# A change to a kernel

A Trainium2 kernel in raw Bass. Each change is traced through the code before it is run; then its result is given, and at the end why.

## The inputs

From the reference program:

~~~python
kernel_name = 'mk_macaron_d1_jaxref_r4_c71fda'
_drawn_inputs = setup_inputs
def setup_inputs(seed: int=0):
    np.random.seed(seed)
    _w = jnp.asarray
    def _L0_attn_setup():
        import jax, jax.numpy as jnp
        import numpy as np
        D_MODEL = 256
        key = jax.random.key(seed)
        kx, kq, kk, kv, ko = jax.random.split(key, 5)
        s = 1.0 / np.sqrt(D_MODEL)
        return {'x': jax.random.normal(kx, (4, 1024, D_MODEL), dtype=jnp.float32), 'W_q': jax.random.normal(kq, (D_MODEL, D_MODEL), dtype=jnp.float32) * s, 'W_k': jax.random.normal(kk, (D_MODEL, D_MODEL), dtype=jnp.float32) * s, 'W_v': jax.random.normal(kv, (D_MODEL, D_MODEL), dtype=jnp.float32) * s, 'W_o': jax.random.normal(ko, (D_MODEL, D_MODEL), dtype=jnp.float32) * s}
    _L0_attn_in = _L0_attn_setup()
    def _L0_ffn_setup():
        import jax, jax.numpy as jnp
        import numpy as np
        B, S, H, FF, E = (4, 1024, 256, 1024, 8)
        EPS = 1e-05
        key = jax.random.key(seed)
        ks = jax.random.split(key, 8)
        std = 0.02
        return {'x': jax.random.normal(ks[0], (B, S, H), jnp.float32), 'norm_weight': jnp.ones((H,), jnp.float32), 'router_w': jax.random.normal(ks[1], (E, H), jnp.float32) * std, 'router_b': jnp.zeros((E,), jnp.float32), 'fc1_w': jax.random.normal(ks[2], (E, FF, H), jnp.float32) * std, 'fc1_b': jnp.zeros((E, FF), jnp.float32), 'fc2_w': jax.random.normal(ks[3], (E, H, FF), jnp.float32) * std, 'fc2_b': jnp.zeros((E, H), jnp.float32)}
    _L0_ffn_in = _L0_ffn_setup()
    _d = {'L0_attn_x': _L0_attn_in['x'], 'L0_attn_W_q': _L0_attn_in['W_q'], 'L0_attn_W_k': _L0_attn_in['W_k'], 'L0_attn_W_v': _L0_attn_in['W_v'], 'L0_attn_W_o': _L0_attn_in['W_o'], 'L0_ffn_norm_weight': _L0_ffn_in['norm_weight'], 'L0_ffn_router_w': _L0_ffn_in['router_w'], 'L0_ffn_router_b': _L0_ffn_in['router_b'], 'L0_ffn_fc1_w': _L0_ffn_in['fc1_w'], 'L0_ffn_fc1_b': _L0_ffn_in['fc1_b'], 'L0_ffn_fc2_w': _L0_ffn_in['fc2_w'], 'L0_ffn_fc2_b': _L0_ffn_in['fc2_b']}
    _x0 = _d['L0_attn_x']
    _d['L0_attn_x'] = jax.random.normal(jax.random.fold_in(jax.random.key(seed), 1), (32, 512, 256), dtype=_x0.dtype)
    del _x0
    return _d
def setup_inputs(seed=0):
    import zlib
    import numpy as np
    out = dict(_drawn_inputs(seed))
    spreads = {'L0_ffn_norm_weight': (1.0, 0.2),
     'L0_ffn_router_b': (0.0, 0.525),
     'L0_ffn_fc1_b': (0.0, 0.276),
     'L0_ffn_fc2_b': (0.0, 0.1)}
    factors = {}
    for name, (base, spread) in spreads.items():
        noise = np.random.default_rng([zlib.crc32(name.encode()), seed]).standard_normal(out[name].shape)
        drawn = base * np.exp(spread * noise) if base else spread * noise
        out[name] = jnp.asarray(drawn.astype(out[name].dtype))
    for name, factor in factors.items():
        out[name] = (out[name] * factor).astype(out[name].dtype)
    return out
~~~

## The kernel

This version passes the check below. Parts that the changes do not touch are left out, as marked.

~~~python
from contextlib import ExitStack
import concourse.bass as bass
from concourse import mybir
from concourse.alu_op_type import AluOpType as ALU
F32 = mybir.dt.float32
F16 = mybir.dt.float16
BF16 = mybir.dt.bfloat16
I32 = mybir.dt.int32
U32 = mybir.dt.uint32
U8 = mybir.dt.uint8
ACT = mybir.ActivationFunctionType
AX = mybir.AxisListType
class Steps:
    def __init__(self, engine, sem):
        self.engine, self.sem, self.n = engine, sem, 0
# ... lines 16 to 20 left out
    def link(self, instruction):
        self.done(instruction)
        self.sync()
def repeat(engine, steps, body, count, last=None, once=None):
    start = steps.n
    body(0)
    per = steps.n - start
    if once:
        once()
        start = steps.n - per
    end = count - 1 if last else count
    with engine.Fori(1, end) as i:
        steps.n = i * per + start
        body(i)
    steps.n = start + end * per
    if last:
        last(end)
def wait(engine, sem, value):
    if not isinstance(value, int) or value > 0:
        engine.wait_ge(sem, value)
def macaron(nc, x, wq, wk, wv, wo_t, norm_w, router_t, router_b, fc1_t, fc1_b, fc2_t, fc2_b, out):
    P = 128
    B, S, D = x.shape
    T = B * S
    NE, _, FF = fc1_t.shape
    CAP = T // NE
    NT = T // P
    KD = D // P
    KF = FF // P
    TG = S // P
    NG = T // S
    NC = CAP // S
    SLOTS = CAP // P
    FC1 = (2, 3, 7)
    EPS = 1e-5
    WS = 64.0
    HS = 16.0
    YS = WS * HS
    SCORE = 1.0 / (D ** 0.5 * WS)
    BITS = 30
    ROUNDS = ((BITS - 16) // 2, 4, 4)
# ... lines 62 to 64 left out
    HF = 4
# ... lines 66 to 74 left out
    gate_d = nc.dram_tensor("gate_d", [NE * T, 1], F32).ap()
# ... lines 76 to 78 left out
    with ctx:
        def sb(name, shape, dt, stack=ctx):
            return stack.enter_context(nc.sbuf_tensor(name, shape, dt))
        def sem(name):
            return ctx.enter_context(nc.semaphore(name))
# ... lines 84 to 87 left out
        ones_h = sb("ones_h", [P, P], F16)
        before = sb("before", [P, P], F32)
        apart = sb("apart", [P, P], I32)
        same_expert = sb("same_expert", [P, P], F32)
        iota_i = sb("iota_i", [P, P], I32)
        slot_row = sb("slot_row", [P, SLOTS * P], F16)
        slot_id = sb("slot_id", [P, SLOTS], F32)
        first_row = sb("first_row", [P, NE, 1], F32)
        tile_at = sb("tile_at", [P, NE], F32)
        one_two_three = sb("one_two_three", [P, 3], F32)
        part_i = sb("part_i", [P, 1], I32)
        minus_half = sb("minus_half", [P, 2, TG], F32)
        eps = sb("eps", [P, 2, TG], F32)
        minus_one = sb("minus_one", [P, 2, TG], F32)
        pick0 = sb("pick0", [P, 1], F32)
        pick1 = sb("pick1", [P, 1], F32)
        nw = sb("nw", [P, KD], F32)
# ... lines 105 to 111 stand in the diff
        rw_h = sb("rw_h", [P, KD, NE], F16)
        rw_l = sb("rw_l", [P, KD, NE], F16)
        g_h = sb("g_h", [P, KD, D], F16)
        g_l = sb("g_l", [P, KD, D], F16)
        m_h = sb("m_h", [P, KD, D], F16)
        m_l = sb("m_l", [P, KD, D], F16)
# ... lines 118 to 120 left out
        nt = sb("nt", [P, 7, RING, TG], F32)
        zs = sb("zs", [P, RING, TG], F32)
        zb = sb("zb", [P, RING, TG], F32)
        ffn = ExitStack()
# ... lines 125 to 137 stand in the diff
        counts = sb("counts", [P, NE, P], F16, ffn)
        counts_now = sb("counts_now", [P, P], F16, ffn)
        first = sb("first", [P, NE, 1], F32, ffn)
        last_of = sb("last_of", [P, NE, 1], F32, ffn)
        tile_of = sb("tile_of", [P, SLOTS * P], F16, ffn)
        below = sb("below", [P, SLOTS * P], F16, ffn)
# ... lines 144 to 154 stand in the diff
        xt_l = sb("xt_l", [P, 2, KD, S], F16, shared)
        hf = sb("hf", [P, HF, S], F32, shared)
        hid_h = sb("hid_h", [P, 2, KF, S], F16, shared)
        hid_l = sb("hid_l", [P, 2, KF, S], F16, shared)
        ys = sb("ys", [P, 2, TG, D], F32, shared)
# ... lines 160 to 170 left out
        thr = sb("thr", [P, 1], I32, rout)
        cand = sb("cand", [P, 3], I32, rout)
# ... lines 173 to 211 left out
        ps = [ctx.enter_context(nc.psum_tensor(f"ps{i}", [P, 2, 512], F32)) for i in range(4)]
        def bank(i):
            return ps[i // 2][:, i % 2, :]
# ... lines 215 to 223 left out
        s_tp, s_th, s_tl = sem("s_tp"), sem("s_th"), sem("s_tl")
        s_lg, s_lge = sem("s_lg"), sem("s_lge")
        s_copy = sem("s_copy")
        s_passed = [sem("s_passed0"), sem("s_passed1")]
# ... lines 228 to 234 stand in the diff
        s_w1h, s_w1, s_w2h, s_w2 = sem("s_w1h"), sem("s_w1"), sem("s_w2h"), sem("s_w2")
        s_xe = [sem("s_xe0"), sem("s_xe1")]
        s_sc = [sem("s_sc0"), sem("s_sc1")]
        s_xt, s_xth, s_xtl = sem("s_xt"), sem("s_xth"), sem("s_xtl")
# ... lines 239 to 245 stand in the diff
        s_u, s_uh, s_ul = sem("s_u"), sem("s_uh"), sem("s_ul")
        s_v, s_vh, s_vl = sem("s_v"), sem("s_vh"), sem("s_vl")
        s_z2t, s_z2h, s_z2l = sem("s_z2t"), sem("s_z2h"), sem("s_z2l")
        s_aux, s_trp = sem("s_aux"), sem("s_trp")
# ... lines 250 to 252 left out
        def turns(engine, turn, steps=None):
# ... lines 254 to 266 left out
        def flat(t):
            return t.rearrange("p a b -> p (a b)")
# ... lines 269 to 274 left out
        def _(sp):
            steps = Steps(sp, None)
            for dst, src in ((nw[:, :], norm_w), (rb[:, :], router_b.rearrange("(a e) -> a e", a=1).broadcast_to([P, NE])),
                             (b1[:, :, :], fc1_b),
                             (rw[:, :, :], router_t.rearrange("(k p) e -> p k e", p=P))):
                sp.dma_start(dst, src).then_inc(s_small, 16)
            def attention_weights():
                for dst, src in ((wst[:, 0], wq.rearrange("(k p) e -> p k e", p=P)),
# ... lines 283 to 285 left out
                    sp.dma_start(dst, src).then_inc(s_wst, 16)
            def scan_turns(i):
                for u in range(WIDE):
                    g = WIDE * i + u
                    wait(sp, s_z, g - WIDE + 1)
                    sp.dma_start(xin[:, u], group(xf, g)).then_inc(s_in[u], 16)
                    if on(g - LEAD):
                        z_out(g - LEAD, (u - LEAD) % 2)
            def z_out(g, v):
                sp.wait_ge(s_z, g + 1)
                sp.dma_start(group(z_d, g), zz[:, v]).then_inc(s_zst[v], 16)
            repeat(sp, steps, scan_turns, NG // WIDE, once=attention_weights)
            for g in range(NG - LEAD, NG):
                z_out(g, g % 2)
            sp.dma_start(x1_d.rearrange("(a b) d -> a (b d)", b=8), xf.rearrange("(a b) d -> a (b d)", b=8)).then_inc(s_copy, 16)
            for u in range(2):
# ... lines 302 to 318 stand in the diff
                if on(c):
                    wait(sp, s_x2, TG * (c - RING + 1))
                    sp.dma_start(xin[:, u], group(x1_d, c)).then_inc(s_in[u], 16)
                if on(c - 3):
                    v = (u - 3) % 2
                    sp.wait_ge(s_x2, TG * (c - 2))
                    sp.dma_start(group(outf, c - 3), x2[:, v]).then_inc(s_x2st[v], 16)
                if on(c - 4):
                    sp.wait_ge(s_z2, c - 3)
                    sp.dma_start(group(z_d, c - 4), z2[:, u % 2]).then_inc(s_zst[u % 2], 16)
            turns(sp, att_turn)
            for u in range(2):
                sp.wait_ge(s_x2st[u], 16 * (NG // 2))
                sp.wait_ge(s_zst[u], 16 * NG)
            stage_end(sp, 3)
            ffn_loads(1)
            stage_end(sp, 4)
        @block.gpsimd
        def _(pool):
# ... lines 338 to 368 left out
            def row_factors(at, n):
# ... lines 370 to 378 left out
                steps.link(pool.tensor_tensor(zs[:, at:at + n, :], r, r2, ALU.mult))
                return pool.tensor_tensor(zb[:, at:at + n, :], minus_m, zs[:, at:at + n, :], ALU.mult)
# ... lines 381 to 385 left out
            repeat(pool, steps, scan_turns, NG // WIDE)
            stage_end(pool, 1)
            def gate_sums(layer):
                pool.wait_ge(s_mask, layer + 1)
                steps.link(pool.tensor_tensor(gate[:, :, :], mask[:, :, :], p_r[:, :, :], ALU.mult))
                steps.link(pool.tensor_tensor(gsum[:, :, :], gate[:, 0:NE // 2, :], gate[:, NE // 2:NE, :], ALU.add))
                n = NE // 4
                while n > 1:
                    steps.link(pool.tensor_tensor(gsum[:, 0:n, :], gsum[:, 0:n, :], gsum[:, n:2 * n, :], ALU.add))
                    n //= 2
                pool.tensor_tensor(gsum[:, 0, :], gsum[:, 0, :], gsum[:, 1, :], ALU.add).then_inc(s_gsum, 1)
            def gates(layer):
# ... lines 398 to 450 stand in the diff
            ffn_rows(0, z_d, x1_d)
            stage_end(pool, 2)
            def att_turn(c, u):
                if on(c):
# ... lines 455 to 468 left out
        def _(act):
            steps = Steps(act, s_act)
            def copy(dst, src, **kw):
                return act.activation(dst, src, ACT.Copy, **kw)
# ... lines 473 to 477 left out
            copy(nbias[:, 0:1], nws[:, 0:1]).then_inc(s_split, 1)
# ... lines 479 to 484 left out
            def th(g, u):
                for k in range(KD):
# ... lines 487 to 489 left out
                    copy(zt_h[:, u, k, :], ps[u][:, k, :]).then_inc(s_th, 1)
# ... lines 491 to 504 left out
            repeat(act, steps, scan_turns, NG // WIDE, once=attention_weights)
            th(NG - 1, (NG - 1) % 2)
            stage_end(act, 1)
            def route(layer):
# ... lines 509 to 511 left out
                octets = flat(ps[1][:, :, :]).bitcast(U8).rearrange("p (n four) -> p n four", four=4)
                for k in range(2):
                    last = copy(byte[:, k, :], octets[:, :, 1 - k])
                last.then_inc(s_bytes, 1)
                act.wait_ge(s_pt, 2 * layer + 2)
                copy(flat(p_r[:, :, :]), flat(ps[0][:, :, :])).then_inc(s_prr, 1)
                act.wait_ge(s_above, layer + 1)
                for e in range(NE):
# ... lines 520 to 596 stand in the diff
            def hi_halves(ready, n, dst, done, b=4):
                for k in range(KD):
                    act.wait_ge(ready, KD * n + (k + 1))
                    copy(dst[:, k * S:(k + 1) * S], bank(b + k)).then_inc(done, 1)
            def pth(a, q):
                act.wait_ge(s_ptp, TG * a + (q + 1))
                wait(act, s_o, TG * a + (q - 1))
                copy(pt_h[:, q % 2, 0:P * (q + 1)], bank(6 + q % 2)[:, 0:P * (q + 1)]).then_inc(s_pth, 1)
            def att_turn(c, u):
                f, a, r = c - 1, c - 2, c - 3
                if on(a):
                    for q in range(TG):
# ... lines 609 to 612 left out
                        act.activation(pr[:, q, 0:P * (q + 1)], bank(q)[:, 0:P * (q + 1)], ACT.Exp,
                                       bias=nbias[:, q:q + 1], scale=SCORE, accum_out=rsum[:, u % 2, q:q + 1]).then_inc(s_prob, 1)
# ... lines 615 to 645 left out
        def _(dve):
# ... lines 647 to 669 left out
            def tl(g, u):
                for k in range(KD):
                    dve.wait_ge(s_th, KD * g + (k + 1))
                    dve.tensor_tensor(zt_l[:, u, k, :], ps[u][:, k, :], zt_h[:, u, k, :], ALU.subtract).then_inc(s_tl, 1)
            def group_logits(g, b, earlier=0):
                dve.wait_ge(s_lg, g + (earlier + 1))
                dve.scalar_tensor_tensor(logits[:, bass.ds(g * TG, TG), :], bank(b)[:, 0:TG * NE].rearrange("p (t e) -> p t e", t=TG), 1.0 / WS,
                                         rb[:, :].unsqueeze(1).broadcast_to([P, TG, NE]), ALU.mult, ALU.add).then_inc(s_lge, 1)
# ... lines 678 to 697 left out
            def route(layer):
# ... lines 699 to 704 left out
                dve.tensor_tensor(by_tile, by_tile, over_e(mx), ALU.subtract).then_inc(s_route, 1)
# ... lines 706 to 708 left out
                dve.tensor_tensor(by_tile, by_tile, over_e(inv), ALU.mult).then_inc(s_route, 1)
# ... lines 710 to 715 left out
                for part in range(3):
# ... lines 717 to 724 left out
                    for i in range(ROUNDS[part]):
# ... lines 726 to 729 left out
                        final = i == ROUNDS[part] - 1
# ... lines 731 to 757 left out
                dve.tensor_scalar(thr_m[:, :], ones[:, :], thr[:, :].bitcast(F32), None, ALU.mult).then_inc(s_route, 1)
# ... lines 759 to 767 left out
                dve.tensor_tensor(n_equal, scan[:, :, P - 1], prev, ALU.subtract).then_inc(s_aux, 1)
# ... lines 769 to 774 left out
                dve.tensor_tensor(mask[:, :, :], scan2[:, :, :], above[:, :, :], ALU.add).then_inc(s_mask, 1)
# ... lines 776 to 778 left out
                dve.tensor_tensor(n_mask, scan[:, :, P - 1], prev, ALU.subtract).then_inc(s_aux, 1)
# ... lines 780 to 785 left out
            def gate_scale(layer):
# ... lines 787 to 789 left out
                dve.tensor_scalar(ginv[:, :], ginv[:, :], 0.5 / YS, None, ALU.mult).then_inc(s_ginv, 1)
            def wait_tr(layer, k):
                dve.wait_ge(s_trp, 3 * layer + k + 1)
            def tiles(e, E):
                wait(dve, s_pick, NC * E)
                steps.done(dve.tensor_copy(counts_now[:, :], counts[:, e, :]))
                steps.done(dve.tensor_scalar(tile_of[:, :], slot_row[:, :], first[:, e, :], None, ALU.is_ge))
                link(dve.tensor_scalar(below[:, :], slot_row[:, :], last_of[:, e, :], None, ALU.is_lt))
                dve.tensor_tensor(tile_of[:, :], tile_of[:, :], below[:, :], ALU.mult).then_inc(s_tiles, 1)
            def count_slots(E, q):
                dve.wait_ge(s_pick, NC * E + q + 1)
                for j in range(SLOTS // NC):
                    k = q * (SLOTS // NC) + j
                    steps.done(dve.tensor_scalar(seen[:, j, 0:P - 1], bank(6)[:, j * P:j * P + P - 1], slot_id[:, k:k + 1], 0.0,
                                                 ALU.is_le, ALU.add, accum_out=found[:, k:k + 1]))
                steps.sync()
                part = slice(q * (SLOTS // NC), (q + 1) * (SLOTS // NC))
                dve.tensor_tensor(tok_f[:, part], found[:, part], bank(6).rearrange("p (j n) -> p j n", n=P)[:, :, P - 1],
# ... lines 808 to 898 stand in the diff
            def lo_halves(ready, n, dst, hi, done, b=4):
                for k in range(KD):
                    dve.wait_ge(ready, KD * n + (k + 1))
                    cols = slice(k * S, (k + 1) * S)
                    dve.tensor_tensor(dst[:, cols], bank(b + k), hi[:, cols], ALU.subtract).then_inc(done, 1)
            def ptl(a, q):
                dve.wait_ge(s_pth, TG * a + (q + 1))
                dve.tensor_tensor(pt_l[:, q % 2, 0:P * (q + 1)], bank(6 + q % 2)[:, 0:P * (q + 1)],
                                  pt_h[:, q % 2, 0:P * (q + 1)], ALU.subtract).then_inc(s_ptl, 1)
            def residual(a, q, v, ring):
                if q == 0:
# ... lines 910 to 912 left out
                    link(dve.tensor_scalar(rinv[:, :], rsum[:, v, :], WS, None, ALU.mult))
                    link(dve.reciprocal(rinv[:, :], rinv[:, :]))
                dve.wait_ge(s_o, TG * a + (q + 1))
                dve.scalar_tensor_tensor(x2[:, v, q, :], bank(q)[:, 0:D], rinv[:, q:q + 1], xin[:, ring, q, :],
                                         ALU.mult, ALU.add).then_inc(s_x2, 1)
            def att_turn(c, u):
                f, a, r, v, ring = c - 1, c - 2, c - 3, u % 2, (u - 2) % RING
                def biases(q):
# ... lines 921 to 924 left out
                    dve.tensor_scalar(nbias[:, q:q + 1], nmax[:, q:q + 1], SCORE, None, ALU.mult).then_inc(s_max, 1)
# ... lines 926 to 963 left out
        def _(pe):
            def split3(dst, lhs, rhs, first=True, last=True):
                (lh, ll), (rh, rl) = lhs, rhs
                pe.matmul(dst, lh, rh, start=first, stop=False)
                pe.matmul(dst, lh, rl, start=False, stop=False)
                return pe.matmul(dst, ll, rh, start=False, stop=last)
# ... lines 970 to 978 left out
            def transposes(dst, src, done, free):
                for k in range(KD):
                    free(k)
                    for t in range(TG):
                        last = pe.transpose(dst[:, k, t * P:(t + 1) * P], src[:, t, k * P:(k + 1) * P], ident[:, :])
                    last.then_inc(done, 1)
# ... lines 985 to 992 left out
            def tz(g, v):
                pe.wait_ge(s_z, g + 1)
                transposes(ps[v], zz[:, v], s_tp, lambda k: wait(pe, s_tl, KD * (g - 2) + (k + 1)))
# ... lines 996 to 1011 left out
            def route(layer):
                pe.wait_ge(s_route, 3 * layer + 2)
                for b in range(NT // PER):
                    last = pe.transpose(ps[1][:, b // 4, (b % 4) * P:(b % 4 + 1) * P], logits[:, b * PER:(b + 1) * PER, :].rearrange("p t e -> p (t e)"), ident[:, :])
                last.then_inc(s_pt, 1)
                for e in range(NE):
                    last = pe.transpose(ps[0][:, e // 4, (e % 4) * P:(e % 4 + 1) * P], logits[:, :, e], ident[:, :])
                last.then_inc(s_pt, 1)
                for i in range(SEARCH):
                    pe.wait_ge(s_cnt, SEARCH * layer + i + 1)
                    pe.matmul(bank(4)[:, 0:3], same_expert[:, :], count[:, :], start=True, stop=True).then_inc(s_tot, 1)
                pe.wait_ge(s_route, 3 * layer + 3)
                pe.transpose(bank(5)[:, 0:P], thr_m[:, :], ident[:, :]).then_inc(s_trp, 1)
                pe.wait_ge(s_aux, 2 * layer + 1)
                pe.wait_ge(s_nabove, layer + 1)
                pe.matmul(bank(5)[:, P:P + NE], ones[:, :], per_expert[:, ABOVE, :], start=True, stop=True)
                pe.matmul(bank(5)[:, P + NE:P + 2 * NE], before[:, :], per_expert[:, EQUAL, :], start=True, stop=True).then_inc(s_trp, 1)
# ... lines 1029 to 1063 stand in the diff
                    wait(pe, s_seen, NC * E + q)
                    for j in range(SLOTS // NC):
# ... lines 1066 to 1103 stand in the diff
            def scores(a, v, q):
                if q == 0:
                    pe.wait_ge(s_ul, KD * (a + 1))
                wait(pe, s_x2, TG * (a - 1) + q + 1)
                if q < KD:
                    wait(pe, s_z2l, KD * (a - 2) + (q + 1))
                dst = bank(q)[:, 0:P * (q + 1)]
                for k in range(KD):
                    cols = slice(q * P, (q + 1) * P)
                    split3(dst, (u_h[:, k, cols], u_l[:, k, cols]),
                           (zt_h[:, v, k, 0:P * (q + 1)], zt_l[:, v, k, 0:P * (q + 1)]), k == 0, False)
                pe.matmul(bank(q)[:, P * q:P * (q + 1)], ident_b[:, :], causal[:, :], start=False, stop=True).then_inc(s_s, 1)
            def pt(a, q):
# ... lines 1117 to 1120 left out
                for k in range(q + 1):
                    last = pe.transpose(bank(6 + q % 2)[:, k * P:(k + 1) * P], pr[:, q, k * P:(k + 1) * P], ident[:, :])
                last.then_inc(s_ptp, 1)
            def values(a, q):
# ... lines 1125 to 1127 left out
                for k in range(q + 1):
                    cols = slice(k * P, (k + 1) * P)
# ... lines 1130 to 1132 left out
            def att_turn(c, u):
# ... lines 1134 to 1170 left out
                if on(f):
                    for h in range(2):
                        pe.wait_ge(s_ul, KD * f + (h + 1))
                        for t in (2 * h, 2 * h + 1):
                            for k in range(KD):
                                cols = slice(t * P, (t + 1) * P)
# ... lines 1177 to 1212 left out
~~~

## The check

Each version is built for the chip and then run in the instruction-level simulator with its race detector on. The run must end, and the outputs must be finite and agree with the reference within bounds. A version can fail by a data race, a semaphore race, a deadlock, NaN or inf, wrong values, a read of memory that it has not written, or a refusal by the build. The simulator fills memory that was never written with NaN and refuses most reads of bytes that still belong to an earlier tile. The race detector takes semaphore waits and drains, with what follows from them, as order. Queue order serves between TensorE's matmuls and transposes, except in the row-tile case below; on another engine it does not order a compute instruction's write after an earlier compute instruction's read, whatever the distance. It also counts as data races, when nothing orders them, two engines on one PSUM bank and 32-partition quadrant, reads included; two matmuls from different row tiles of one tiling mode into one bank and quadrant; and two Pool instructions in which different Q7 cores both read or both write the same 16 partitions, the cores being counted from each operand's start partition. A wait on an engine's compute instruction covers its earlier compute instructions. Most reads of SBUF or PSUM bytes last written under another tensor's name are refused, padding included.

## Change 1, to the kernel above

~~~diff
--- before.py
+++ after.py
@@ -105,7 +105,6 @@
         nws = sb("nws", [P, KD], F32)
         rb = sb("rb", [P, NE], F32)
         b1 = sb("b1", [P, NE, KF], F32)
-        b1_now = sb("b1_now", [P, KF], F32)
         warm = sb("warm", [P, 1], F32)
         rw = sb("rw", [P, KD, NE], F32)
         rws = sb("rws", [P, KD, NE], F32)
@@ -125,13 +124,13 @@
         w1_st = sb("w1_st", [P, KD, FF], F32, ffn)
         w2_st = sb("w2_st", [P, KF, D], F32, ffn)
         b2_st = sb("b2_st", [P, D], F32, ffn)
-        w1_h = sb("w1_h", [P, KD, FF], F16, ffn)
-        w1_l = sb("w1_l", [P, KD, FF], F16, ffn)
-        w2_h = sb("w2_h", [P, KF, D], F16, ffn)
-        w2_l = sb("w2_l", [P, KF, D], F16, ffn)
+        w1_h = sb("w1_h", [P, 2, KD, FF], F16, ffn)
+        w1_l = sb("w1_l", [P, 2, KD, FF], F16, ffn)
+        w2_h = sb("w2_h", [P, 2, KF, D], F16, ffn)
+        w2_l = sb("w2_l", [P, 2, KF, D], F16, ffn)
         b2_h = sb("b2_h", [P, D], F16, ffn)
         b2_l = sb("b2_l", [P, D], F16, ffn)
-        b2_r = sb("b2_r", [P, D], F16, ffn)
+        b2_r = sb("b2_r", [P, 2, D], F16, ffn)
         gate = sb("gate", [P, NE, P], F32, ffn)
         gsum = sb("gsum", [P, NE // 2, P], F32, ffn)
         ginv = sb("ginv", [P, P], F32, ffn)
@@ -144,11 +143,9 @@
         seen = sb("seen", [P, NC, P], F16, ffn)
         found = sb("found", [P, SLOTS], F32, ffn)
         tok_f = sb("tok_f", [P, SLOTS], F32, ffn)
-        at_next = sb("at_next", [P, SLOTS], I32, ffn)
-        w_next = sb("w_next", [P, SLOTS], F32, ffn)
-        w_now = sb("w_now", [P, SLOTS], F32, ffn)
-        tok_next = sb("tok_next", [P, SLOTS], I32, ffn)
-        tok_now = sb("tok_now", [P, SLOTS], I32, ffn)
+        tok = sb("tok", [P, 2, SLOTS], I32, ffn)
+        gate_at = sb("gate_at", [P, 2, SLOTS], I32, ffn)
+        weight = sb("weight", [P, 2, SLOTS], F32, ffn)
         shared = ExitStack()
         xe = sb("xe", [P, 2, TG, D], F32, shared)
         xt_h = sb("xt_h", [P, 2, KD, S], F16, shared)
@@ -228,7 +225,8 @@
         s_top = sem("s_top")
         s_above, s_nabove = sem("s_above"), sem("s_nabove")
         s_mask, s_gsum, s_ginv = sem("s_mask"), sem("s_gsum"), sem("s_ginv")
-        s_gate, s_gate_d, s_weight = sem("s_gate"), sem("s_gate_d"), sem("s_weight")
+        s_gate, s_gate_d = sem("s_gate"), sem("s_gate_d")
+        s_weight = [sem("s_weight0"), sem("s_weight1")]
         s_bytes = sem("s_bytes")
         s_exp, s_pt, s_route, s_prr, s_cnt, s_tot = (sem(n) for n in ("s_exp", "s_pt", "s_route", "s_prr", "s_cnt", "s_tot"))
         s_w1d, s_w2d, s_b2d = sem("s_w1d"), sem("s_w2d"), sem("s_b2d")
@@ -239,7 +237,7 @@
         s_h, s_gelu, s_hh, s_hl = sem("s_h"), sem("s_gelu"), sem("s_hh"), sem("s_hl")
         s_y, s_ys = sem("s_y"), sem("s_ys")
         s_tiles, s_pick, s_seen = sem("s_tiles"), sem("s_pick"), sem("s_seen")
-        s_idx, s_now = sem("s_idx"), sem("s_now")
+        s_idx, s_b2 = sem("s_idx"), sem("s_b2")
         s_s, s_max, s_prob = sem("s_s"), sem("s_max"), sem("s_prob")
         s_ptp, s_pth, s_ptl = sem("s_ptp"), sem("s_pth"), sem("s_ptl")
         s_o, s_x2 = sem("s_o"), sem("s_x2")
@@ -302,17 +300,17 @@
                 sp.wait_ge(s_zst[u], 16 * (NG // 2))
             stage_end(sp, 1)
             def ffn_loads(layer):
-                def load(e):
+                for e in range(NE):
                     E = e + layer * NE
-                    wait(sp, s_w1, E)
+                    wait(sp, s_w1, KD * E)
                     sp.dma_start(w1_st[:, :, :], fc1_t[e].rearrange("(k p) f -> p k f", p=P)).then_inc(s_w1d, 16)
                     wait(sp, s_w2, 4 * E)
+                    wait(sp, s_b2, E)
                     sp.dma_start(w2_st[:, :, :], fc2_t[e].rearrange("(k p) d -> p k d", p=P)).then_inc(s_w2d, 16)
                     sp.dma_start(b2_st[:, :], fc2_b[e].rearrange("(a d) -> a d", a=1).broadcast_to([P, D])).then_inc(s_b2d, 16)
-                def gates():
-                    sp.wait_ge(s_gate, layer + 1)
-                    sp.dma_start(gate_d.rearrange("(e t p) a -> t e (p a)", e=NE, p=P), gate[:, :, :]).then_inc(s_gate_d, 16)
-                repeat(sp, steps, load, NE, once=gates)
+                    if e == 0:
+                        sp.wait_ge(s_gate, layer + 1)
+                        sp.dma_start(gate_d.rearrange("(e t p) a -> t e (p a)", e=NE, p=P), gate[:, :, :]).then_inc(s_gate_d, 16)
             ffn_loads(0)
             stage_end(sp, 2)
             def att_turn(c, u):
@@ -398,53 +396,47 @@
                 pool.wait_ge(s_ginv, layer + 1)
                 pool.tensor_tensor(gate[:, :, :], gate[:, :, :], ginv[:, :].unsqueeze(1).broadcast_to([P, NE, P]), ALU.mult).then_inc(s_gate, 1)
             def ffn_rows(layer, rows, acc):
-                def gather(E, c):
-                    n = NC * E + c
+                N0, E0 = layer * NC * NE, layer * NE
+                LAST = NC * NE
+                def gather(n):
+                    E, c = divmod(n, NC)
+                    pool.wait_ge(s_idx, E + 1)
                     wait(pool, s_xt, KD * (n - 1))
                     pool.sem_inc(s_passed[0], 1)
                     for t in range(TG):
                         k = TG * c + t
-                        pool.indirect_dma_start(xe[:, c % 2, t, :], None, rows,
-                                                bass.IndirectOffsetOnAxis(ap=tok_next[:, k:k + 1].bitcast(U32), axis=0)).then_inc(s_xe[c % 2], 16)
-                def weights(E):
-                    wait(pool, s_now, E)
+                        pool.indirect_dma_start(xe[:, n % 2, t, :], None, rows,
+                                                bass.IndirectOffsetOnAxis(ap=tok[:, E % 2, k:k + 1].bitcast(U32), axis=0)).then_inc(s_xe[n % 2], 16)
+                def weights(n):
+                    E, c = divmod(n, NC)
+                    pool.wait_ge(s_idx, E + 1)
+                    wait(pool, s_ys, TG * NC * (E - 1))
                     pool.sem_inc(s_passed[0], 1)
-                    for k in range(SLOTS):
-                        pool.indirect_dma_start(w_next[:, k:k + 1], None, gate_d,
-                                                bass.IndirectOffsetOnAxis(ap=at_next[:, k:k + 1].bitcast(U32), axis=0)).then_inc(s_weight, 16)
-                def scatter(E, c):
-                    n = NC * E + c
-                    if c == 0:
-                        pool.wait_ge(s_now, E + 1)
+                    for t in range(TG):
+                        k = TG * c + t
+                        pool.indirect_dma_start(weight[:, E % 2, k:k + 1], None, gate_d,
+                                                bass.IndirectOffsetOnAxis(ap=gate_at[:, E % 2, k:k + 1].bitcast(U32), axis=0)).then_inc(s_weight[n % 2], 16)
+                def scatter(n):
+                    E, c = divmod(n, NC)
                     pool.wait_ge(s_ys, TG * (n + 1))
                     pool.sem_inc(s_passed[0], 1)
                     for t in range(TG):
                         k = TG * c + t
-                        pool.indirect_dma_start(acc, bass.IndirectOffsetOnAxis(ap=tok_now[:, k:k + 1].bitcast(U32), axis=0),
-                                                ys[:, c % 2, t, :], None, compute_op=ALU.add).then_inc(s_sc[c % 2], 16)
-                def expert(e, final=False):
-                    E = e + layer * NE
-                    gather(E, 3)
-                    scatter(E, 0)
-                    if not final:
-                        pool.wait_ge(s_idx, E + 2)
-                        gather(E + 1, 0)
-                        gather(E + 1, 1)
-                    scatter(E, 1)
-                    if not final:
-                        weights(E + 1)
-                    scatter(E, 2)
-                    if not final:
-                        gather(E + 1, 2)
-                    scatter(E, 3)
-                pool.wait_ge(s_idx, layer * NE + 1)
-                for c in range(3):
-                    gather(layer * NE, c)
+                        pool.indirect_dma_start(acc, bass.IndirectOffsetOnAxis(ap=tok[:, E % 2, k:k + 1].bitcast(U32), axis=0),
+                                                ys[:, n % 2, t, :], None, compute_op=ALU.add).then_inc(s_sc[n % 2], 16)
+                gather(N0)
+                gather(N0 + 1)
                 gates(layer)
                 pool.wait_ge(s_gate_d, 16 * (layer + 1))
-                weights(layer * NE)
+                weights(N0)
+                weights(N0 + 1)
                 pool.wait_ge(s_copy, 16)
-                repeat(pool, steps, expert, NE, lambda e: expert(e, True))
+                for m in range(LAST + 1):
+                    if m + 2 < LAST:
+                        gather(N0 + m + 2)
+                        weights(N0 + m + 2)
+                    if m >= 1:
+                        scatter(N0 + m - 1)
                 for u in range(2):
                     pool.wait_ge(s_sc[u], 16 * TG * (NC // 2) * NE * (layer + 1))
             gate_sums(0)
@@ -520,77 +512,64 @@
                     last = copy(above_out[:, e, :], above[:, e, :], accum_out=per_expert[:, ABOVE, e:e + 1])
                 last.then_inc(s_nabove, 1)
             def ffn(layer):
-                def xt_hi(E, c):
-                    n = NC * E + c
+                N0, E0 = layer * NC * NE, layer * NE
+                LAST = NC * NE
+                def xt_hi(n):
                     wait(act, s_h, KF * (n - 1))
                     for k in range(KD):
                         act.wait_ge(s_xt, KD * n + (k + 1))
-                        copy(xt_h[:, c % 2, k, :], ps[0][:, k, :]).then_inc(s_xth, 1)
-                def bias(e, E):
-                    wait(act, s_gelu, KF * NC * E)
-                    steps.link(copy(b1_now[:, :], b1[:, e, :]))
-                def gelu(E, c, f):
-                    n = NC * E + c
+                        copy(xt_h[:, n % 2, k, :], ps[0][:, k, :]).then_inc(s_xth, 1)
+                def gelu(n, f):
+                    e = n // NC - E0
                     if f == 0:
                         wait(act, s_y, TG * (n - 1))
                     act.wait_ge(s_h, KF * n + f + 1)
                     wait(act, s_hl, KF * n + f - (HF - 1))
-                    act.activation(hf[:, f % HF, :], bank(FC1[f % 3]), ACT.Gelu, bias=b1_now[:, f:f + 1],
+                    act.activation(hf[:, f % HF, :], bank(FC1[f % 3]), ACT.Gelu, bias=b1[:, e, f:f + 1],
                                    scale=1.0 / WS).then_inc(s_gelu, 1)
                     act.wait_ge(s_gelu, KF * n + f + 1)
-                    copy(hid_h[:, c % 2, f, :], hf[:, f % HF, :], scale=HS).then_inc(s_hh, 1)
-                def w1_hi(E):
-                    act.wait_ge(s_w1d, 16 * (E + 1))
-                    wait(act, s_h, KF * NC * E)
-                    for k in range(KD):
-                        last = copy(w1_h[:, k, :], w1_st[:, k, :], scale=nws[:, k:k + 1])
-                    last.then_inc(s_w1h, 1)
+                    copy(hid_h[:, n % 2, f, :], hf[:, f % HF, :], scale=HS).then_inc(s_hh, 1)
+                def w1_hi(E, k):
+                    if k == 0:
+                        act.wait_ge(s_w1d, 16 * (E + 1))
+                        wait(act, s_h, KF * NC * (E - 1))
+                    copy(w1_h[:, E % 2, k, :], w1_st[:, k, :], scale=nws[:, k:k + 1]).then_inc(s_w1h, 1)
                 def w2_hi(E, h):
                     if h == 0:
                         act.wait_ge(s_w2d, 16 * (E + 1))
-                        wait(act, s_y, TG * NC * E)
+                        wait(act, s_y, TG * NC * (E - 1))
                     part = slice(h * KF // 4, (h + 1) * KF // 4)
-                    copy(w2_h[:, part, :], w2_st[:, part, :], scale=WS).then_inc(s_w2h, 1)
-                def y_out(E, c):
-                    n = NC * E + c
-                    if c == 0:
-                        act.wait_ge(s_now, E + 1)
-                    wait(act, s_sc[c % 2], 16 * TG * ((NC // 2) * E + c // 2))
+                    copy(w2_h[:, E % 2, part, :], w2_st[:, part, :], scale=WS).then_inc(s_w2h, 1)
+                def y_out(n, t):
+                    E, c = divmod(n, NC)
+                    k = TG * c + t
+                    if t == 0:
+                        act.wait_ge(s_weight[n % 2], 16 * TG * (n // 2 + 1))
+                        wait(act, s_sc[n % 2], 16 * TG * (n // 2))
+                    act.wait_ge(s_y, TG * n + t + 1)
+                    copy(ys[:, n % 2, t, :], bank(4 + t % 2)[:, 0:D], scale=weight[:, E % 2, k:k + 1]).then_inc(s_ys, 1)
+                act.activation(warm[:, :], nws[:, 0:1], ACT.Gelu)
+                for k in range(KD):
+                    w1_hi(E0, k)
+                xt_hi(N0)
+                for h in range(4):
+                    w2_hi(E0, h)
+                for m in range(LAST + 1):
+                    n = N0 + m
+                    ahead, c = n // NC + 1, n % NC
                     for t in range(TG):
-                        k = TG * c + t
-                        act.wait_ge(s_y, TG * n + t + 1)
-                        copy(ys[:, c % 2, t, :], bank(4 + t % 2)[:, 0:D], scale=w_now[:, k:k + 1]).then_inc(s_ys, 1)
-                def expert(e, final=False):
-                    E = e + layer * NE
-                    bias(e, E)
-                    for f in range(KF):
-                        gelu(E, 0, f)
-                        if f % 4 == 1:
-                            w2_hi(E, f // 4)
-                    for f in range(KF):
-                        gelu(E, 1, f)
-                        if f % 4 == 1:
-                            w2_hi(E, 2 + f // 4)
-                    xt_hi(E, 2)
-                    y_out(E, 0)
-                    for f in range(KF):
-                        gelu(E, 2, f)
-                    xt_hi(E, 3)
-                    y_out(E, 1)
-                    for f in range(KF):
-                        gelu(E, 3, f)
-                    if not final:
-                        w1_hi(E + 1)
-                        xt_hi(E + 1, 0)
-                    y_out(E, 2)
-                    if not final:
-                        xt_hi(E + 1, 1)
-                    y_out(E, 3)
-                act.activation(warm[:, :], nws[:, 0:1], ACT.Gelu)
-                w1_hi(layer * NE)
-                xt_hi(layer * NE, 0)
-                xt_hi(layer * NE, 1)
-                repeat(act, steps, expert, NE, lambda e: expert(e, True))
+                        if m < LAST:
+                            gelu(n, 2 * t)
+                            gelu(n, 2 * t + 1)
+                        if m >= 1:
+                            y_out(n - 1, t)
+                        if t == 0 and m + 1 < LAST:
+                            xt_hi(n + 1)
+                        if ahead < E0 + NE:
+                            if c == 1 and t % 2 == 1:
+                                w1_hi(ahead, t // 2)
+                            if c == 2:
+                                w2_hi(ahead, t)
             route(0)
             ffn(0)
             stage_end(act, 2)
@@ -808,91 +787,71 @@
                                   ALU.add).then_inc(s_seen, 1)
             def lists(e, E):
                 for u in range(2):
-                    wait(dve, s_xe[u], 16 * TG * (NC // 2) * E)
-                wait(dve, s_weight, 16 * SLOTS * E)
+                    wait(dve, s_sc[u], 16 * TG * (NC // 2) * (E - 1))
+                    wait(dve, s_weight[u], 16 * TG * (NC // 2) * (E - 1))
                 dve.wait_ge(s_seen, NC * (E + 1))
-                dve.tensor_copy(tok_next[:, :], tok_f[:, :])
-                dve.tensor_scalar(at_next[:, :], tok_f[:, :], first_row[:, e, :], None, ALU.add).then_inc(s_idx, 1)
+                dve.tensor_copy(tok[:, E % 2], tok_f[:, :])
+                dve.tensor_scalar(gate_at[:, E % 2], tok_f[:, :], first_row[:, e, :], None, ALU.add).then_inc(s_idx, 1)
             def ffn(layer):
-                def xt_lo(E, c):
-                    n = NC * E + c
+                N0, E0 = layer * NC * NE, layer * NE
+                LAST = NC * NE
+                def xt_lo(n):
                     for k in range(KD):
                         dve.wait_ge(s_xth, KD * n + (k + 1))
-                        dve.tensor_tensor(xt_l[:, c % 2, k, :], ps[0][:, k, :], xt_h[:, c % 2, k, :], ALU.subtract).then_inc(s_xtl, 1)
-                def hidden_lo(E, c, f):
-                    n = NC * E + c
+                        dve.tensor_tensor(xt_l[:, n % 2, k, :], ps[0][:, k, :], xt_h[:, n % 2, k, :], ALU.subtract).then_inc(s_xtl, 1)
+                def hidden_lo(n, f):
                     dve.wait_ge(s_hh, KF * n + f + 1)
-                    dve.scalar_tensor_tensor(hid_l[:, c % 2, f, :], hf[:, f % HF, :], HS, hid_h[:, c % 2, f, :],
+                    dve.scalar_tensor_tensor(hid_l[:, n % 2, f, :], hf[:, f % HF, :], HS, hid_h[:, n % 2, f, :],
                                              ALU.mult, ALU.subtract).then_inc(s_hl, 1)
-                def w1_lo(E):
-                    dve.wait_ge(s_w1h, E + 1)
-                    for k in range(KD):
-                        last = dve.scalar_tensor_tensor(w1_l[:, k, :], w1_st[:, k, :], nws[:, k:k + 1], w1_h[:, k, :],
-                                                        ALU.mult, ALU.subtract)
-                    last.then_inc(s_w1, 1)
+                def w1_lo(E, k):
+                    dve.wait_ge(s_w1h, KD * E + k + 1)
+                    dve.scalar_tensor_tensor(w1_l[:, E % 2, k, :], w1_st[:, k, :], nws[:, k:k + 1], w1_h[:, E % 2, k, :],
+                                             ALU.mult, ALU.subtract).then_inc(s_w1, 1)
                 def b2_rows(E):
                     dve.wait_ge(s_b2d, 16 * (E + 1))
-                    wait(dve, s_y, TG * NC * E)
+                    wait(dve, s_y, TG * NC * (E - 1))
                     link(dve.tensor_scalar(b2_h[:, :], b2_st[:, :], YS, None, ALU.mult))
                     link(dve.scalar_tensor_tensor(b2_l[:, :], b2_st[:, :], YS, b2_h[:, :], ALU.mult, ALU.subtract))
                     link(dve.tensor_scalar(b2_h[:, :], b2_h[:, :], pick0[:, :], None, ALU.mult))
-                    dve.scalar_tensor_tensor(b2_r[:, :], b2_l[:, :], pick1[:, :], b2_h[:, :], ALU.mult, ALU.add)
+                    dve.scalar_tensor_tensor(b2_r[:, E % 2], b2_l[:, :], pick1[:, :], b2_h[:, :], ALU.mult, ALU.add).then_inc(s_b2, 1)
                 def w2_lo(E, h):
                     dve.wait_ge(s_w2h, 4 * E + h + 1)
                     part = slice(h * KF // 4, (h + 1) * KF // 4)
-                    dve.scalar_tensor_tensor(flat(w2_l[:, part, :]), flat(w2_st[:, part, :]), WS, flat(w2_h[:, part, :]),
+                    dve.scalar_tensor_tensor(flat(w2_l[:, E % 2, part, :]), flat(w2_st[:, part, :]), WS, flat(w2_h[:, E % 2, part, :]),
                                              ALU.mult, ALU.subtract).then_inc(s_w2, 1)
-                def to_now(E):
-                    wait(dve, s_ys, TG * NC * E)
-                    for u in range(2):
-                        wait(dve, s_sc[u], 16 * TG * (NC // 2) * E)
-                    dve.wait_ge(s_weight, 16 * SLOTS * (E + 1))
-                    dve.tensor_copy(w_now[:, :], w_next[:, :])
-                    dve.tensor_copy(tok_now[:, :], tok_next[:, :]).then_inc(s_now, 1)
-                def expert(e, final=False):
-                    E = e + layer * NE
-                    if not final:
-                        tiles(e + 1, E + 1)
-                    for f in range(KF):
-                        hidden_lo(E, 0, f)
-                        if f == 0:
-                            b2_rows(E)
-                        elif f % 4 == 1:
-                            w2_lo(E, f // 4)
-                    if not final:
-                        count_slots(E + 1, 0)
-                    for f in range(KF):
-                        hidden_lo(E, 1, f)
-                        if f % 4 == 1:
-                            w2_lo(E, 2 + f // 4)
-                    if not final:
-                        count_slots(E + 1, 1)
-                    xt_lo(E, 2)
-                    to_now(E)
-                    for f in range(KF):
-                        hidden_lo(E, 2, f)
-                        if f == 0 and not final:
-                            count_slots(E + 1, 2)
-                    if not final:
-                        count_slots(E + 1, 3)
-                        lists(e + 1, E + 1)
-                    xt_lo(E, 3)
-                    for f in range(KF):
-                        hidden_lo(E, 3, f)
-                    if not final:
-                        w1_lo(E + 1)
-                        xt_lo(E + 1, 0)
-                        xt_lo(E + 1, 1)
-                E0 = layer * NE
                 tiles(0, E0)
                 for q in range(NC):
                     count_slots(E0, q)
                 lists(0, E0)
                 gate_scale(layer)
-                w1_lo(E0)
-                xt_lo(E0, 0)
-                xt_lo(E0, 1)
-                repeat(dve, steps, expert, NE, lambda e: expert(e, True))
+                for k in range(KD):
+                    w1_lo(E0, k)
+                xt_lo(N0)
+                b2_rows(E0)
+                for h in range(4):
+                    w2_lo(E0, h)
+                for m in range(LAST):
+                    n = N0 + m
+                    ahead, c = n // NC + 1, n % NC
+                    more = ahead < E0 + NE
+                    if more and c == 0:
+                        tiles(ahead - E0, ahead)
+                    for t in range(TG):
+                        hidden_lo(n, 2 * t)
+                        hidden_lo(n, 2 * t + 1)
+                        if t == 0 and m + 1 < LAST:
+                            xt_lo(n + 1)
+                        if more:
+                            if c < 2 and t % 2 == 1:
+                                count_slots(ahead, 2 * c + t // 2)
+                            if c == 1 and t == 3:
+                                lists(ahead - E0, ahead)
+                            if c == 2 and t < 2:
+                                w1_lo(ahead, t)
+                            if c == 2 and t == 3:
+                                b2_rows(ahead)
+                            if c == 3:
+                                w2_lo(ahead, t)
             route(0)
             ffn(0)
             stage_end(dve, 2)
@@ -1029,35 +988,37 @@
                 pe.wait_ge(s_aux, 2 * layer + 2)
                 pe.matmul(bank(5)[:, P + 2 * NE:P + 3 * NE], before[:, :], per_expert[:, CHOSEN, :], start=True, stop=True).then_inc(s_trp, 1)
             def ffn(layer):
-                def xt(E, c):
-                    n = NC * E + c
-                    pe.wait_ge(s_xe[c % 2], 16 * TG * ((NC // 2) * E + c // 2 + 1))
-                    transposes(ps[0], xe[:, c % 2], s_xt, lambda k: wait(pe, s_xtl, KD * (n - 1) + (k + 1)))
-                def fc1(E, c):
-                    n = NC * E + c
-                    pe.wait_ge(s_xtl, KD * (n + 1))
-                    if c == 0:
-                        pe.wait_ge(s_w1, E + 1)
+                N0, E0 = layer * NC * NE, layer * NE
+                LAST = NC * NE
+                def xt(n):
+                    pe.wait_ge(s_xe[n % 2], 16 * TG * (n // 2 + 1))
+                    transposes(ps[0], xe[:, n % 2], s_xt, lambda k: wait(pe, s_xtl, KD * (n - 1) + (k + 1)))
+                def fc1(n, f):
+                    E = n // NC
+                    if f == 0:
+                        pe.wait_ge(s_xtl, KD * (n + 1))
+                        if n % NC == 0:
+                            pe.wait_ge(s_w1, KD * (E + 1))
+                    wait(pe, s_gelu, KF * n + (f - 2 if f > 2 else (-1, 0, -2)[f]))
+                    for k in range(KD):
+                        last = split3(bank(FC1[f % 3]), (w1_h[:, E % 2, k, f * P:(f + 1) * P], w1_l[:, E % 2, k, f * P:(f + 1) * P]),
+                                      (xt_h[:, n % 2, k, :], xt_l[:, n % 2, k, :]), k == 0, k == KD - 1)
+                    last.then_inc(s_h, 1)
+                def fc2(n, t):
+                    E = n // NC
+                    if t == 0:
+                        pe.wait_ge(s_hl, KF * (n + 1))
+                        if n % NC == 0:
+                            pe.wait_ge(s_w2, 4 * (E + 1))
+                            pe.wait_ge(s_b2, E + 1)
+                    wait(pe, s_ys, TG * n + t - 1)
+                    dst = bank(4 + t % 2)[:, 0:D]
+                    pe.matmul(dst, ones_h[:, :], b2_r[:, E % 2, :], start=True, stop=False)
                     for f in range(KF):
-                        wait(pe, s_gelu, KF * n + (f - 2 if f > 2 else (-1, 0, -2)[f]))
-                        for k in range(KD):
-                            last = split3(bank(FC1[f % 3]), (w1_h[:, k, f * P:(f + 1) * P], w1_l[:, k, f * P:(f + 1) * P]),
-                                          (xt_h[:, c % 2, k, :], xt_l[:, c % 2, k, :]), k == 0, k == KD - 1)
-                        last.then_inc(s_h, 1)
-                def fc2(E, c):
-                    n = NC * E + c
-                    pe.wait_ge(s_hl, KF * (n + 1))
-                    if c == 0:
-                        pe.wait_ge(s_w2, 4 * (E + 1))
-                    for t in range(TG):
-                        wait(pe, s_ys, TG * n + t - 1)
-                        dst = bank(4 + t % 2)[:, 0:D]
-                        pe.matmul(dst, ones_h[:, :], b2_r[:, :], start=True, stop=False)
-                        for f in range(KF):
-                            cols = slice(t * P, (t + 1) * P)
-                            last = split3(dst, (hid_h[:, c % 2, f, cols], hid_l[:, c % 2, f, cols]), (w2_h[:, f, :], w2_l[:, f, :]),
-                                          False, f == KF - 1)
-                        last.then_inc(s_y, 1)
+                        cols = slice(t * P, (t + 1) * P)
+                        last = split3(dst, (hid_h[:, n % 2, f, cols], hid_l[:, n % 2, f, cols]), (w2_h[:, E % 2, f, :], w2_l[:, E % 2, f, :]),
+                                      False, f == KF - 1)
+                    last.then_inc(s_y, 1)
                 def pick(E, q):
                     if q == 0:
                         pe.wait_ge(s_tiles, E + 1)
@@ -1066,38 +1027,22 @@
                         k = q * (SLOTS // NC) + j
                         last = pe.matmul(bank(6)[:, j * P:(j + 1) * P], tile_of[:, k * P:(k + 1) * P], counts_now[:, :], start=True, stop=True)
                     last.then_inc(s_pick, 1)
-                def expert(e, final=False):
-                    E = e + layer * NE
-                    fc1(E, 0)
-                    if not final:
-                        pick(E + 1, 0)
-                    fc1(E, 1)
-                    if not final:
-                        pick(E + 1, 1)
-                    xt(E, 2)
-                    fc2(E, 0)
-                    if not final:
-                        pick(E + 1, 2)
-                    fc1(E, 2)
-                    if not final:
-                        pick(E + 1, 3)
-                    xt(E, 3)
-                    fc2(E, 1)
-                    fc1(E, 3)
-                    if not final:
-                        xt(E + 1, 0)
-                    fc2(E, 2)
-                    if not final:
-                        xt(E + 1, 1)
-                    fc2(E, 3)
-                E0 = layer * NE
                 for q in range(NC):
                     pick(E0, q)
-                xt(E0, 0)
-                xt(E0, 1)
-                for e in range(NE - 1):
-                    expert(e)
-                expert(NE - 1, True)
+                xt(N0)
+                for m in range(LAST + 1):
+                    n = N0 + m
+                    ahead, c = n // NC + 1, n % NC
+                    for t in range(TG):
+                        if m < LAST:
+                            fc1(n, 2 * t)
+                            fc1(n, 2 * t + 1)
+                        if m >= 1:
+                            fc2(n - 1, t)
+                        if t == 0 and m + 1 < LAST:
+                            xt(n + 1)
+                        if ahead < E0 + NE and c < 2 and t % 2 == 0:
+                            pick(ahead, 2 * c + t // 2)
             route(0)
             ffn(0)
             stage_end(pe, 2)
~~~

### Trace

**Step 1. The diff, hunk by hunk.** Sizes: NE=8, KD=2, KF=8, TG=4, NC=4, SLOTS=16, S=512, D=256.
- Allocations: `b1_now` removed. `w1_h/l`, `w2_h/l` and `b2_r` gain a dimension of 2.
- `tok`, `gate_at` and `weight`, all [P,2,16], replace five next/now buffers.
- Semaphores: `s_weight` becomes two, `s_now` goes, `s_b2` comes.
- SP `ffn_loads`: Python loop, `s_w1` counted by KD, new wait on `s_b2`.
- Pool `ffn_rows`: gather, weights and scatter per chunk n, with weights on `s_weight[n % 2]`.
- ACT `ffn`: chunk pipeline, y_out one chunk behind, per-k w1, bias straight from `b1`.
- DVE `lists`: waits on `s_sc` and `s_weight` for E-1. DVE `ffn`: pipelined, with `b2_rows` signalling `s_b2`.
- PE `ffn`: fc1(n), fc2(n-1), xt(n+1) and pick(ahead) interleaved. Banks 0-7 keep their roles.

**Step 2. Space and operands.** Four weight buffers grow by 4096 B each and `b2_r` by 512 B; small buffers change by +64 and -32 B. Growth is 16,928 B per partition. Many allocations are left out, so no total can be formed. `b1[:, e, f:f+1]` is a [P,1] operand, `flat(w2_l[:, E % 2, part, :])` receives three dimensions, and `tok[:, E % 2]` is [P,16]. All are legal SBUF operands.

**Step 3. SP and weight buffers.** Expert 1's w1 load waits `s_w1 >= 2`, both w1_lo of expert 0. The w2 load waits `s_w2 >= 4`, and b2_st is covered by `s_b2 >= 1`. `w1_hi(E,0)` waits `s_h >= 32*(E-1)`: for E=2, 32 means that all fc1 of expert 0 have left slot 0. `w2_hi(2,0)` and `b2_rows(2)` wait `s_y >= 16`, the fc2 count of expert 0. PE waits `s_w1`, `s_w2` and `s_b2` at each expert's first chunk. The double buffers hold.

**Step 4. PSUM.** fc1(n,0) takes bank 2, last used by f=6 of n-1, and waits `s_gelu >= 8n-1`. f=1 takes bank 3 after f=7 (8n); f=2 takes bank 7 after f=5 (8n-2); f=3 waits 8n+1. These match. fc2(n,t) waits `s_ys >= 4n+t-1`, the evacuation two tiles back in its bank. xt(n+1) waits `s_xtl >= 2n+k+1` for each bank of `ps[0]`. Bank 6 still waits `s_seen`. No collision appears.

**Step 5. Could the new order deadlock?** First trip: PE picks for E0, DVE lists, Pool gathers 0 and 1, then gates (DVE `gate_scale` follows lists), then weights 0 and 1. SP writes `gate_d` after its e=0 loads, none of which needs a later step. Turn 1: PE runs fc1(1,0), fc1(1,1), fc2(0,0), xt(2). ACT runs gelu(1,0), gelu(1,1), y_out(0,0), xt_hi(2). DVE runs hidden_lo(1,0), hidden_lo(1,1), xt_lo(2). Each follows its producer. Count q of expert 1 comes at (c,t) = (0,1), (0,3), (1,1), (1,3), then lists(1), before Pool's gather(4) at m=2. Lists(2) at m=5 needs scatters 0-3; scatter(3) is Pool m=4. Last trip m=32: only fc2(31), y_out(31) and scatter(31) run. No cycle appears.

**Step 6. xe, ys and chunk buffers.** gather(n+2) waits `s_xt >= 2(n+1)`, so xt(n) has run, and xt(n) had waited for gather(n)'s full count. Hence `s_xe[n % 2]` never has two groups in flight. scatter(n+2) waits for y_out(n+2), which waits `s_sc[n % 2] >= 64*((n+2)//2)`, thus scatter(n). `hid_h` waits `s_y >= 4(n-1)`, and `xt_h` waits `s_h >= 8(n-1)`; both free the buffer of n-2.

**Step 7. Does s_weight have the same protection?** Each weights(n) issues four DMAs, 64 counts, on `s_weight[n % 2]`. Its waits are `s_idx >= E+1` and `s_ys >= 16*(E-1)`. Pool order in layer 0:
- before the loop: gather 0, gather 1, gates, weights 0, weights 1;
- m=0: gather 2, weights 2 (`s_weight[0]`);
- m=1: gather 3, weights 3, scatter 0, which waits `s_ys >= 4`;
- m=2: gather 4, weights 4 (`s_weight[0]` again), then scatter 1.

The consumer of weights(2) is y_out(2), which waits `s_weight[0] >= 64*(2//2+1) = 128`. The question is whether weights(2) is known to be complete when weights(4) is issued. gather(4) waits `s_xt >= 6`, so xt(2) has run; that proves gather(2) landed, but gather(2) was issued before weights(2). scatter(0) proves y_out(0), which proved only weights(0), 64 counts. weights(4) itself waits `s_idx >= 2`. Lists(1) waits `s_weight[u] >= 0`, which is skipped, and `16*(E-1)` is 0 as well. y_out(2) sits in ACT turn 3 and nothing before weights(4) requires it.

So weights(2) and weights(4) can both be in flight on `s_weight[0]`. Unless something that ACT has waited for by then proves weights(2) complete, the count 128 can be made of 64 from weights(0), part of weights(2) and part of weights(4).

**Step 8. Could the shared Pool queue close it?** The Trainium skill's page "DMA: Bandwidth & Descriptors" says that completion is not FIFO per issuing engine, and that with two DMAs in flight on one semaphore a later one's early completions can fill the count; it asks for one semaphore per in-flight slot. `pool.sem_inc(s_passed[0], 1)` is an increment with no DMA completion behind it. Queue order therefore does not close the question.

**Step 9. Middle trip.** At m=6, weights(8) waits `s_ys >= 16`, proving y_out(3) only, and the previous scatter(4) proves y_out(4). weights(6), on the same semaphore, is proven by y_out(6) in turn 7. The pattern is steady: two groups per semaphore may be open in every turn. The old form waited `s_now >= E` before each new 256-count batch, and `to_now` had waited for the full `s_weight`. Removing `s_now` removed that order; the new `s_ys` wait protects the `weight` slot against overwriting, not the semaphore.

**Step 10. tok and gate_at reuse.** lists(2) waits `s_sc[u] >= 128`, which is sound for `tok`. Its `s_weight[u] >= 128` is for `gate_at`; in DVE turn 5 the scatters of expert 0 already imply y_out(2) and y_out(3).

**Step 11. Weighing.** The double buffers, the banks and the progress of the pipeline hold by count. The fault is the wait `s_weight[n % 2] >= 16*TG*(n//2+1)`, which increments of weights(n) and weights(n+2) can both meet, first at y_out(2) in layer 0. It stands in the order relation rather than in one schedule, so a detector should report it even when values come out right. A data race on `weight` would be the same defect under another name. The forecast is a semaphore race.

Verdict before the run: it fails with a semaphore race (chance of passing: 10 in 100).

### Result

The version failed with a semaphore race.

~~~text
SemaphoreRace: Activation (I-4343) waits for semaphore $141 s_weight0 >= 64, which can be met by Pool (I-742) (incremented it to 16), Pool (I-745) (incremented it to 32), Pool (I-748) (incremented it to 48), Pool (I-751) (incremented it to 64) and also by Pool (I-786) (incremented it to 80), Pool (I-789) (incremented it to 96), Pool (I-792) (incremented it to 112), Pool (I-795) (incremented it to 128): on hardware the wait may pass after either.
~~~

## Trying a fix

Step 7 found this fault: in the message, y_out(0) waits `s_weight0 >= 64`; weights(0) supplies 16 to 64, and weights(2), issued at m=0 without a completion wait, supplies 80 to 128. Removing `s_now` likewise unordered scatter(4) after scatter(3), so both orders need restoring on Pool.

~~~diff
--- before.py
+++ after.py
@@ -412,4 +412,5 @@
                     pool.wait_ge(s_idx, E + 1)
                     wait(pool, s_ys, TG * NC * (E - 1))
+                    wait(pool, s_weight[n % 2], 16 * TG * (n // 2))
                     pool.sem_inc(s_passed[0], 1)
                     for t in range(TG):
@@ -420,4 +421,7 @@
                     E, c = divmod(n, NC)
                     pool.wait_ge(s_ys, TG * (n + 1))
+                    if c == 0:
+                        for u in range(2):
+                            wait(pool, s_sc[u], 16 * TG * (NC // 2) * E)
                     pool.sem_inc(s_passed[0], 1)
                     for t in range(TG):
~~~

Each weights group now starts after the previous full count on its semaphore, which also makes the `s_weight` waits in `lists` unambiguous. At c=0 both `s_sc` counts equal all earlier experts' scatters, so accumulates of different experts on one row cannot overlap. The new waits depend only on DMAs already issued and add no cycle or space. The remaining risk is a fault in left-out lines, or another order lost with `s_now`. Chance of passing: 87 in 100.

The patched version passed the check.

The pass confirms the new `s_weight` order in the simulator; the patched version was not run on a chip. The patch cures the reported race and gives up overlap of `weights(n)` with `weights(n - 2)`. By the code, without the `s_sc` hunk `scatter(4)` is issued with nothing proving `scatter(3)` complete, and the two can add to one row of `acc`. Its `u = 0` wait adds nothing, since `y_out(n)` already waited for that count. Step 7 named a later pair.

## Why change 1 failed

The skill's DMA page gives the rule that decides the case: one semaphore per in-flight slot, since a later DMA's early completions can fill the count. Before the change, the single `s_weight` was protected by `wait(pool, s_now, E)`, after `to_now` had waited for the full count.

A chip could be harmed too: the page reports stale data observed on trn2 from this sharing, and here `ys` could be scaled by a `weight` not yet landed. This kernel's failure on a chip was not run.

The trace in hindsight. Step 7 decided it, with step 8 rightly refusing queue order. The place in step 11 is false: "first at y_out(2) in layer 0". The message shows `y_out(0)`. Step 7 had listed the issue order but tested only the pair 2 and 4. Its sentence that `y_out(0)` "proved only weights(0), 64 counts" is false for the same reason: part of the 64 can come from `weights(2)`, so that wait does not prove even `weights(0)` complete. The message does not show the later pair. Step 9's general statement of two open groups covers the reported pair, but it follows the loss of `s_now` for the weights only, not for the scatters into `acc`.

The patched version's pass settles, for the simulator, the doubts on space, PSUM banks, weight slots and deadlock in steps 2 to 6. Step 2 left the space total open because of left-out lines.

To carry over. When DMAs are issued further ahead on alternating semaphores, check each wait that counts an earlier group but not the new one on the same semaphore: unless the waiting engine already knows the counted group complete, the new group's increments must be ordered after that wait or after the increments that it counted. Begin with the first pair, whose earlier group is issued in the prologue, and take a buffer-reuse wait for that proof only if what it waits for follows the completion of the counted group.
